# A change to a kernel

A Trainium2 kernel in raw Bass. Each change is traced through the code before it is run; then its result is given, and at the end why.

## The inputs

From the reference program:

~~~python
kernel_name = 'mk_flamingo_gated_d1_seqx_r8_8a0301'
~~~

The reference program's inputs, by name, type and shape:

~~~text
x: float32 [128, 64, 128]
ctx_1024: float32 [128, 64, 128]
g_xattn: float32 [1]
g_ffn: float32 [1]
L0_xattn_W_q: float32 [128, 128]
L0_xattn_b_q: float32 [128]
L0_xattn_W_k: float32 [128, 128]
L0_xattn_b_k: float32 [128]
L0_xattn_W_v: float32 [128, 128]
L0_xattn_b_v: float32 [128]
L0_xattn_W_o: float32 [128, 128]
L0_xattn_b_o: float32 [128]
L0_ffn_w_red: float32 [128, 16]
L0_ffn_wg: float32 [8, 16]
L0_ffn_W1: float32 [8, 128, 256]
L0_ffn_b1: float32 [8, 256]
L0_ffn_W2: float32 [8, 256, 128]
L0_ffn_b2: float32 [8, 128]
~~~

## The kernel

This version passes the check below. Parts that the changes do not touch are left out, as marked.

~~~python
from contextlib import ExitStack
import concourse.bass as bass
from concourse import mybir
ALU = mybir.AluOpType
ACT = mybir.ActivationFunctionType
F32 = mybir.dt.float32
BF16 = mybir.dt.bfloat16
U32 = mybir.dt.uint32
I32 = mybir.dt.int32
AX_X = mybir.AxisListType.X
P = 128
D = 128
H = 16
DK = D // H
S = 64
B = 128
N = B * S
CU = 4
CT = CU * P
NC = N // CT
NU = N // P
RT = 4
HI = H // RT
EPS = 1e-5
ISC = float(DK) ** -0.5
NE = 8
GD = 16
HID = 256
HH = HID // P
NT = (N + NE * (P - 1)) // P
RW = D + 16
NX = NE + 1
DX = D + NX
R_MEAN, R_RSTD, R_GATE, R_ID = DX - 1, DX, DX + 1, DX + 2
ROWS = N + P
NB = 16
LAG1, LAG2, LAGV, LAGO = 4, 10, 11, 12
GROUPS = [(0, 12), (12, 24), (24, 36), (36, 44), (44, 52), (52, 56), (56, 60), (60, 64)]
LAST, LISTED = len(GROUPS) - 1, 3
EARLY = GROUPS[LISTED][1]
T1 = (EARLY * P - NE * (P - 1)) // P
T2 = NT - T1
SLOTS = NU + LAGO
def route_slots(g):
    r = GROUPS[g][1]
    if g <= LISTED:
        return r + 12, r + 13, r + 14, r + 17, r + 18, r + (19 if g < LISTED else 18)
    if g < LAST - 1:
        return r + 11, r + 12, r + 12, r + 13, r + 14, r + 14
    return r + 11, r + 11, r + 11, r + 12, r + 12, r + 13
def gated_block(nc, x, ctx_in, g_xattn, g_ffn, W_q, b_q, W_k, b_k, W_v, b_v, W_o, b_o, w_red, wg, W1, b1, W2, b2, out):
    es = ExitStack()
    with es:
        def sb(name, shape, dt=F32):
            return es.enter_context(nc.sbuf_tensor(name, shape, dt))
        def pb(name, shape, dt=F32):
            return es.enter_context(nc.psum_tensor(name, shape, dt))
        def sem(name):
            return es.enter_context(nc.semaphore(name))
# ... lines 60 to 62 left out
        records = nc.dram_tensor("records", [NE * ROWS + P, RW], F32, kind="Internal").ap()
        b2_parts = nc.dram_tensor("b2_parts", [3, NE * D], BF16, kind="Internal").ap()
        ident = sb("ident", [P, P])
# ... lines 66 to 69 left out
        one, warm = sb("one", [1, 1]), sb("warm", [1, 1])
# ... lines 71 to 98 left out
        XR = sb("XR", [P, NU, RW])
        X = XR[:, :, 0:D]
        XC = [sb(f"XC{i}", [P, CU, D]) for i in range(3)]
        C = [sb(f"C{i}", [P, CU, D]) for i in range(2)]
# ... lines 103 to 109 left out
        cT, xwT = sb("cT", [P, CT]), sb("xwT", [P, P])
# ... lines 111 to 116 left out
        V = [sb(f"V{i}", [P, CU, H, 32]) for i in range(3)]
        mx = [sb(f"mx{i}", [P, RT, P // RT]) for i in range(2)]
        mS = [sb(f"mS{i}", [P, P], BF16) for i in range(2)]
        MD = [sb(f"MD{i}", [P, 2, P], BF16) for i in range(2)]
        PT = [sb(f"PT{i}", [P, H, S]) for i in range(2)]
        TV = sb("TV", [P, 2 * CU, 32])
        rec = sb("rec", [P, 2 * CU, 2])
        NV = sb("NV", [P, 2 * CU, 2, DK])
        OT = [sb(f"OT{i}", [P, P]) for i in range(2)]
# ... lines 126 to 133 left out
        eid, row = sb("eid", [P, NT], I32), sb("row", [P, NT], I32)
# ... lines 135 to 143 left out
        fx = [sb(f"fx{i}", [P, D]) for i in range(2)]
        fxT = [sb(f"fxT{i}", [P, P]) for i in range(2)]
        w1s = [sb(f"w1s{i}", [P, HID]) for i in range(2)]
        fgT = [sb(f"fgT{i}", [P, HH, P]) for i in range(2)]
        sc = pb("sc", [P, RT, 512])
        pv = pb("pv", [P, 512])
        m0, m1, m2 = (pb(n, [P, 512]) for n in ("m0", "m1", "m2"))
        x_in = [sem(f"x_in{i}") for i in range(3)]
        c_in = [sem(f"c_in{i}") for i in range(2)]
        qk_in, w_in = sem("qk_in"), sem("w_in")
        we_in, bp_out, bs_in, w1_in, w1_ok = (sem(n) for n in ("we_in", "bp_out", "bs_in", "w1_in", "w1_ok"))
        ident_ok, const_ok, zero_v, zero_p = sem("ident_ok"), sem("const_ok"), sem("zero_v"), sem("zero_p")
        pstep, one_ok = sem("pstep"), sem("one_ok")
# ... lines 157 to 165 left out
        q_ps, k_ps, v_ps = (sem(n) for n in ("q_ps", "k_ps", "v_ps"))
        qb_ok, qf_ok, kb_ok, kT_ok, v_ok = (sem(n) for n in ("qb_ok", "qf_ok", "kb_ok", "kT_ok", "v_ok"))
        kd_in = [sem(f"kd_in{i}") for i in range(2)]
        qd_in = [sem(f"qd_in{i}") for i in range(3)]
        md_ok = sem("md_ok")
        imask_ok, par_ok, bkp_ok = sem("imask_ok"), sem("par_ok"), sem("bkp_ok")
        s1_ps, mxa_ok, mx_ok, mT_ps, mS_ok, s2_ps, pt_ok = (sem(n) for n in ("s1_ps", "mxa_ok", "mx_ok", "mT_ps", "mS_ok", "s2_ps", "pt_ok"))
        pv_ps, tv_ok, rec_ok, nv_ok, ot_ok, x1_ok = (
            sem(n) for n in ("pv_ps", "tv_ok", "rec_ok", "nv_ok", "ot_ok", "x1_ok"))
        gsq_ok, gve_ok, g_pay, xw_ps, xwT_ok, xwt_ps, lgx_ok = (
            sem(n) for n in ("gsq_ok", "gve_ok", "g_pay", "xw_ps", "xwT_ok", "xwt_ps", "lgx_ok"))
        wt_ps, wt_ok, woc_ps, wox_ok, std_ok, peak_ok, lead_ok = (
            sem(n) for n in ("wt_ps", "wt_ok", "woc_ps", "wox_ok", "std_ok", "peak_ok", "lead_ok"))
# ... lines 179 to 186 left out
        NQK, NWI, NWE = 4, 9, 1 + NE
        def pv_turn(k):
            return k - LAGV + 1
        def block_of(t, b):
            return slice(32 * t, 32 * t + 32), slice(S * b, S * b + S)
        def tokens(n, b):
            u = n % CU
            return slice(P * u + S * b, P * u + S * b + S)
# ... lines 195 to 200 left out
        def first_of_four(i):
            return (i if i < T1 else i - T1) % 4 == 0
        def four(i):
            return range(i, min(i + 4, T1 if i < T1 else NT))
# ... lines 205 to 207 left out
            def load_x(c):
                sp.dma_start(XC[c % 3][:, :, :], x_t[:, CU * c:CU * c + CU]).then_inc(x_in[c % 3], 16)
            def load_c(c):
                sp.dma_start(C[c % 2][:, :, :], c_t[:, CU * c:CU * c + CU]).then_inc(c_in[c % 2], 16)
# ... lines 212 to 246 left out
            def next_loads(s):
                if s + 2 < NC:
                    sp.wait_ge(cT_ps, s + 1)
                    load_c(s + 2)
                if s + 3 < NC:
                    sp.wait_ge(xn_ok, s + 1)
                    sp.wait_ge(xb_ok, s + 1)
                    load_x(s + 3)
# ... lines 255 to 275 left out
            def record(i):
                q = i % NB
                if i >= NB:
                    sp.wait_ge(scat[q], 16 * (i // NB))
                if first_of_four(i):
                    row_of.update(zip(four(i), nc.values_load_multi_w_load_instructions(
                        row[0:1, four(i).start:four(i).stop], (mybir.EngineType.SP,), min_val=0, max_val=NE * ROWS,
                        skip_runtime_bounds_check_because="a count of rows, cut at the blank block's first")[1]))
                sp.dma_start(rr[q][:, :], records[bass.ds(row_of.pop(i), P), :]).then_inc(r_in[q], 16)
# ... lines 285 to 321 left out
            def with_bias(c):
                if c < 2:
                    pool.wait_ge(std_ok, 2)
                    nc.gpsimd.tensor_scalar(XR[:, CU * c:CU * c + CU, R_MEAN], XR[:, CU * c:CU * c + CU, R_MEAN], bmean[:, 1:2], None,
                                            ALU.add)
                nc.gpsimd.tensor_tensor(X[:, CU * c:CU * c + CU, :], XC[c % 3][:, :, :],
                                        tgbo[:, :].rearrange("p (o d) -> p o d", o=1).to_broadcast([P, CU, D]),
                                        ALU.add).then_inc(xb_ok, 1)
            def norm(c):
                deviation(c)
                pool.wait_ge(xT_ps, c)
                for u in range(CU):
                    i = nc.gpsimd.tensor_scalar(xn[:, u, :], XC[c % 3][:, u, :], mv[c % 2][:, u, 0:1], rstd[:, u:u + 1],
                                                ALU.subtract, ALU.mult)
                i.then_inc(xn_ok, 1)
                with_bias(c)
            def gate_norm(c):
                pool.wait_ge(gsq_ok, CU * c + CU)
                if c >= 1:
                    pool.wait_ge(g_pay, c)
                nc.gpsimd.tensor_scalar(gve[:, :], gsq[c % 2][:, :], 1.0 / D, EPS, ALU.mult, ALU.add).then_inc(gve_ok, 1)
                pool.wait_ge(gve_ok, c + 1)
                nc.gpsimd.tensor_tensor(XR[:, CU * c:CU * c + CU, R_RSTD], gve[:, :], mhalf[:, :], ALU.pow).then_inc(g_pay, 1)
            def fold_bias(half):
                pool.wait_ge(w1_in, 16 * 2 * NE)
                r = slice(NE // 2 * half, NE // 2 * half + NE // 2)
                nc.gpsimd.tensor_tensor(w1[:, r, :], w1[:, r, :], w1l[:, r, :], ALU.subtract).then_inc(w1_ok, 1)
            def send(first, last):
                for u in range(first, last):
                    for g in range(len(GROUPS)):
                        if u == GROUPS[g][0]:
                            pool.wait_ge(pos_ok, g + 1)
                            pool.wait_ge(gate_ok, g + 1)
                    nc.gpsimd.indirect_dma_start(out=records, out_offset=bass.IndirectOffsetOnAxis(ap=pos[:, u:u + 1], axis=0),
                                                 in_=XR[:, u, :], in_offset=None).then_inc(rec_out if u < EARLY else rec_late, 16)
# ... lines 357 to 387 left out
            def spread(c):
                pool.wait_ge(mS_ok, c + 1)
                if c == 0:
                    pool.wait_ge(imask_ok, 1)
                if c >= 2:
                    pool.wait_ge(s2_ps, CU * (c - 1))
                nc.gpsimd.tensor_tensor(MD[c % 2][:, :, :],
                                        mS[c % 2][:, :].rearrange("p (o t) -> p o t", o=1).to_broadcast([P, 2, P]),
                                        imask[:, :].rearrange("p (i o) -> p i o", o=1).to_broadcast([P, 2, P]),
                                        ALU.mult).then_inc(md_ok, 1)
# ... lines 398 to 423 left out
        def _(act):
# ... lines 425 to 431 left out
            def permuted(w, wp):
                nc.scalar.activation(wp[:, :].rearrange("p (t d i) -> p t d i", t=RT, d=DK),
                                     w[:, :].rearrange("p (t i d) -> p t d i", t=RT, d=DK), ACT.Copy).then_inc(perm_ok, 1)
            def permuted_biases():
                for i in range(2):
                    b_ = nc.scalar.activation(browp[:, i, :].rearrange("o (t d i) -> o t d i", t=RT, d=DK),
                                              brow[:, i, :].rearrange("o (t i d) -> o t d i", t=RT, d=DK), ACT.Copy)
                b_.then_inc(brow_ok, 1)
            permuted(wk, wkp)
            def bias_columns():
                act.wait_ge(bcol_ps, 1)
                nc.scalar.mul(b16[:, 0:1], m2[:, 0:1], ISC)
                nc.scalar.activation(b16[:, 1:2], m2[:, 1:2], ACT.Copy).then_inc(b16_ok, 1)
                act.wait_ge(b16_ok, 1)
                act.wait_ge(par_ok, 1)
                nc.scalar.activation(bkp[:, :], par[:, :], ACT.Copy, scale=b16[:, 1:2]).then_inc(bkp_ok, 1)
                act.wait_ge(bkp_ok, 1)
            def gate_exp(g):
                m = GROUPS[g][1] - GROUPS[g][0]
                act.wait_ge(diff_ok, g + 1)
                nc.scalar.activation(ey[:, 0:m, :], ex[:, 0:m, :], ACT.Exp).then_inc(ex_ok, 1)
            def gate_tanh(g):
                m = GROUPS[g][1] - GROUPS[g][0]
                act.wait_ge(diff_ok, g + 1)
                nc.scalar.activation(ey[:, 0:m, :], ex[:, 0:m, :], ACT.Tanh, scale=0.5).then_inc(ex_ok, 1)
            def squares(n):
                c, u = n // CU, n % CU
                act.wait_ge(x1_ok, n + 1)
                if n >= 1:
                    act.wait_ge(gsq_ok, n)
                if c >= 2 and u == 0:
                    act.wait_ge(g_pay, c - 1)
                nc.scalar.activation(dev2[:, :], X[:, n, :], ACT.Square, bias=XR[:, n, R_MEAN:R_MEAN + 1], scale=-1.0,
                                     accum_out=gsq[c % 2][:, u:u + 1]).then_inc(gsq_ok, 1)
            def reduced_weights():
                act.wait_ge(wgn_ps, 1)
                nc.scalar.activation(wredT[:, :], m2[0:GD, 0:P], ACT.Copy, accum_out=wmean[:, 0:1]).then_inc(wsum_ok, 1)
                act.wait_ge(wsum_ok, 1)
                nc.scalar.mul(wmean[:, 1:2], wmean[:, 0:1], -1.0 / D).then_inc(wsum_ok, 1)
                nc.scalar.activation(wgT[:, :], m2[0:GD, P:P + NE], ACT.Copy).then_inc(wgT_ok, 1)
                act.wait_ge(wsum_ok, 2)
                nc.scalar.activation(wredT[:, :], m2[0:GD, 0:P], ACT.Identity, bias=wmean[:, 1:2]).then_inc(wgT_ok, 1)
            def gate_weights_end():
                act.wait_ge(wc_ps, 1)
                nc.scalar.activation(wc[:, 0:NE], m2[:, 0:NE], ACT.Copy).then_inc(wc_ok, 1)
            def turned_weights():
                act.wait_ge(wt_ps, 1)
                nc.scalar.activation(wt[:, :, :].rearrange("p a c -> p (a c)"), pv[:, P:3 * P], ACT.Copy).then_inc(wt_ok, 1)
            def output_logits():
                act.wait_ge(woc_ps, 1)
                nc.scalar.activation(clog[:, :], pv[:, NX:2 * NX], ACT.Copy)
                nc.scalar.activation(wox[:, D:DX], pv[:, 0:NX], ACT.Copy).then_inc(wox_ok, 1)
            def turned_context(s):
                act.wait_ge(cT_ps, s + 1)
                if s >= 1:
                    act.wait_ge(v_ps, s)
                nc.scalar.activation(cT[:, :], m1[:, :], ACT.Copy).then_inc(cT_sb, 1)
            def keys(s):
                act.wait_ge(k_ps, s + 1)
                if s >= 1:
                    act.wait_ge(kd_in[(s - 1) % 2], 16 * HI * ((s - 1) // 2 + 1))
                nc.scalar.activation(kb[:, :], m1[:, :], ACT.Identity, bias=b16[:, 1:2]).then_inc(kb_ok, 1)
            def keys_turned(s):
                if s >= 3:
                    act.wait_ge(s2_ps, CU * (s - 2))
                for p in range(2):
                    i = nc.scalar.activation(kT[s % 3][:, :, :, p, :], m1[:, :].rearrange("r (u b k) -> r u b k", u=CU, b=2),
                                             ACT.Identity, bias=bkp[:, p:p + 1], scale=par[:, p:p + 1])
                i.then_inc(kT_ok, 1)
            def f_turned(k):
                act.wait_ge(f_tr, k + 1)
                if k >= 2:
                    act.wait_ge(f_h, k - 1)
                nc.scalar.activation(fxT[k % 2][:, :], sc[:, k % 2, 0:P], ACT.Copy).then_inc(f_xT, 1)
            def f_gelu(i):
                act.wait_ge(f_h, i + 1)
                if i >= 2:
                    act.wait_ge(f_o, i - 1)
                nc.scalar.activation(fgT[i % 2][:, :, :].rearrange("p m t -> p (m t)"), sc[:, 2 + i % 2, 0:HID],
                                     ACT.Gelu).then_inc(f_gT, 1)
            for k in range(SLOTS):
                s, j = k // CU, k % CU
                n = k - LAG2
                if 0 <= n < NU:
                    act.wait_ge(s2_ps, n + 1)
                    act.wait_ge(mxa_ok, min(k - LAG1 + 1, NU))
                    if n >= 2:
                        act.wait_ge(pv_ps, pv_turn(n - 2 + LAGV))
                    pt = PT[n % 2][:, :, :].rearrange("p (t i) q -> p t (i q)", t=RT)
                    nc.scalar.activation(pt[:, 0:2], sc[:, 0:2, 256:512], ACT.Exp)
                    act.wait_ge(mx_ok, min(k - LAG1 + 1, NU))
                    nc.scalar.activation(pt[:, 2:4], sc[:, 2:4, 256:512], ACT.Exp).then_inc(pt_ok, 1)
                if k == 7:
                    gate_weights_end()
                if k == 0:
                    turned_context(0)
                    permuted(wq, wqp)
                    permuted_biases()
                    bias_columns()
                    keys(0)
                if j == 0 and s < NC:
                    act.wait_ge(xT_ps, s + 1)
                    if s >= 2:
                        act.wait_ge(xw_ps, s - 1)
                    nc.scalar.activation(xT[s % 2][:, :], m0[:, :], ACT.Copy).then_inc(xT_sb, 1)
                if k == 0:
                    keys_turned(0)
# ... lines 539 to 546 left out
                if j == 2 and s < NC:
                    act.wait_ge(q_ps, s + 1)
                    if s >= 2:
                        act.wait_ge(s1_ps, CU * (s - 1))
                    nc.scalar.activation(qb[s % 2][:, :], m0[:, :], ACT.Identity, bias=b16[:, 0:1], scale=ISC).then_inc(qb_ok, 1)
                    if s >= 1:
                        act.wait_ge(qd_in[(s - 1) % 3], 16 * HI * ((s - 1) // 3 + 1))
                    nc.scalar.activation(Qf[:, :], m0[:, :], ACT.Identity, bias=b16[:, 0:1], scale=ISC).then_inc(qf_ok, 1)
                if j == 3 and s < NC:
                    act.wait_ge(v_ps, s + 1)
# ... lines 557 to 559 left out
                        act.wait_ge(pv_ps, pv_turn(CU * (s - 3) + CU - 1 + LAGV))
                    for p in range(2):
                        r = slice(S * p, S * p + S)
                        i = nc.scalar.activation(V[s % 3][r, :, :, DK * p:DK * p + DK].rearrange("p u h d -> p (u h) d"),
                                                 m1[r, :].rearrange("p (a d) -> p a d", d=DK), ACT.Copy)
                    i.then_inc(v_ok, 1)
                if j == 0 and 2 <= s < NC + 2:
                    act.wait_ge(mT_ps, s - 1)
                    if s >= 4:
                        act.wait_ge(md_ok, s - 3)
                    nc.scalar.activation(mS[s % 2][:, :], m2[:, 0:P], ACT.Copy, scale=-1.0).then_inc(mS_ok, 1)
                if j == 3 and 1 <= s < NC + 1:
                    act.wait_ge(xw_ps, s)
                    if s >= 2:
                        act.wait_ge(xwt_ps, s - 1)
                    nc.scalar.activation(xwT[:, :], m2[:, P:2 * P], ACT.Copy).then_inc(xwT_ok, 1)
                if k == 5:
                    reduced_weights()
                if k == 6:
                    turned_weights()
                if k == 10:
                    output_logits()
# ... lines 582 to 600 left out
        def _(dve):
            vc = [0]
            def link(i):
                vc[0] += 1
                i.then_inc(chain, 1)
                dve.wait_ge(chain, vc[0])
# ... lines 607 to 610 left out
            dve.wait_ge(ident_ok, 1)
            nc.vector.tensor_reduce(par[:, :], ident[:, :].rearrange("p (a l) -> p l a", l=2), AX_X, ALU.add).then_inc(par_ok, 1)
            nc.vector.memset(mx[0][:, :, :], 0.0)
            nc.vector.memset(mx[1][:, :, :], 0.0)
# ... lines 615 to 620 left out
            def stat(n):
                c, u = n // CU, n % CU
                if u == 0:
                    dve.wait_ge(x_in[c % 3], 16 * (c // 3 + 1))
                if c >= 1:
                    dve.wait_ge(mv_ok, n - CU + 1)
                nc.vector.bn_stats(st[:, u, :], XC[c % 3][:, u, :]).then_inc(st_ok, 1)
# ... lines 628 to 639 left out
            def norm(c):
                dve.wait_ge(rstd_ok, c + 1)
                if c >= 1:
                    dve.wait_ge(xT_ps, c)
                for u in range(CU):
                    i = nc.vector.tensor_scalar(xn[:, u, :], XC[c % 3][:, u, :], mv[c % 2][:, u, 0:1], rstd[:, u:u + 1],
                                                ALU.subtract, ALU.mult)
                i.then_inc(xn_ok, 1)
# ... lines 648 to 659 left out
            link(nc.vector.tensor_tensor(wg2[:, :], wgs[:, :], wgs[:, :], ALU.mult))
            nc.vector.tensor_reduce(nrm[:, 0:1], wg2[:, :], AX_X, ALU.add).then_inc(nrm_ok, 1)
            nc.vector.memset(Qd[1][:, :, :], 0.0).then_inc(zero_v, 1)
            norm(1)
            def bias_row():
                dve.wait_ge(bvo_ps, 1)
                link(nc.vector.tensor_tensor(tgbo[:, :], m2[:, 128:128 + D], bo[:, :], ALU.add))
                dve.wait_ge(tg_ok, 1)
                link(nc.vector.tensor_scalar(tgbo[:, :], tgbo[:, :], tg[:, 0:1], None, ALU.mult))
                link(nc.vector.tensor_reduce(bmean[:, 0:1], tgbo[:, :], AX_X, ALU.add))
                nc.vector.tensor_scalar_mul(bmean[:, 1:2], bmean[:, 0:1], 1.0 / D).then_inc(tgbo_ok, 1)
            def make_masks():
                with nc.allow_low_precision("zeros and ones"):
                    nc.vector.tensor_reduce(imask[:, :], ident[:, :].rearrange("p (a i l) -> p i a l", i=2, l=2),
                                            mybir.AxisListType.XY, ALU.add).then_inc(imask_ok, 1)
                link(nc.vector.tensor_reduce(usum[:, :].rearrange("p (a o) -> p a o", o=1),
                                             ident[:, :].rearrange("p (t a i) -> p a t i", t=RT, i=HI),
                                             mybir.AxisListType.XY, ALU.add))
                dve.wait_ge(par_ok, 1)
                link(nc.vector.tensor_tensor(upar[:, :, :], usum[:, 0:CU].rearrange("p (u o) -> p u o", o=1).to_broadcast([P, CU, 2]),
                                             par[:, :].rearrange("p (o l) -> p o l", o=1).to_broadcast([P, CU, 2]), ALU.mult))
                nc.vector.tensor_copy(usel[:, :, :, :].rearrange("p u l k -> p (u l) k"),
                                      upar[:, :, :].rearrange("p u (l o) -> p (u l) o", o=1).to_broadcast([P, 2 * CU, S])
                                      ).then_inc(sel_ok, 1)
            def v_sums(i):
                dve.wait_ge(hsel_ok, 1)
                dve.wait_ge(zero_p, i + 1)
                nc.vector.tensor_copy(V[i][:, :, :, 2 * DK:2 * DK + 2].rearrange("p u h r -> p (u h) r"),
                                      hsel[:, :].rearrange("p (o l) -> p o l", o=1).to_broadcast([P, CU * H, 2])
                                      ).then_inc(vden_ok, 1)
            def gate_weights():
                dve.wait_ge(nrm_ok, 2)
                link(nc.vector.tensor_scalar_max(nrm[:, 2:3], nrm[:, 1:2], 1e-4))
                link(nc.vector.reciprocal(nrm[:, 0:1], nrm[:, 2:3]))
                nc.vector.tensor_scalar(wgn[:, :], wgs[:, :], nrm[:, 0:1], None, ALU.mult).then_inc(wgn_ok, 1)
            def x_logits(c):
                dve.wait_ge(xwt_ps, c + 1)
                dve.wait_ge(mS_ok, c + 1)
                dve.wait_ge(std_ok, c + 1)
                nc.vector.tensor_tensor(XR[:, CU * c:CU * c + CU, D:D + NE],
                                        m2[:, 2 * P:3 * P].rearrange("p (u r) -> p u r", u=CU)[:, :, 0:NE],
                                        std[c % 3][:, :].rearrange("p (u o) -> p u o", o=1).to_broadcast([P, CU, NE]),
                                        ALU.mult).then_inc(lgx_ok, 1)
            def split_biases():
                dve.wait_ge(we_in, 16)
                link(nc.vector.tensor_copy(bhl[:, 0, :], bw[:, :]))
                link(nc.vector.tensor_tensor(br[:, 0, :], bw[:, :], bhl[:, 0, :], ALU.subtract))
                link(nc.vector.tensor_copy(bhl[:, 1, :], br[:, 0, :]))
                link(nc.vector.tensor_tensor(br[:, 1, :], br[:, 0, :], bhl[:, 1, :], ALU.subtract))
                nc.vector.tensor_copy(bhl[:, 2, :], br[:, 1, :]).then_inc(bhl_ok, 1)
            def wide(ap, m):
                return ap.rearrange("p (u o) -> p u o", o=1).to_broadcast([P, m, NE])
            def per_expert(ap, m):
                return ap.rearrange("p (o e) -> p o e", o=1).to_broadcast([P, m, NE])
            def route_peak(g):
                f, l = GROUPS[g]
                m = l - f
                e_, c_ = ex[:, 0:m, :], col[:, :, 0:m]
                dve.wait_ge(x1_ok, l)
                link(nc.vector.tensor_tensor(e_, XR[:, f:l, D:D + NE], per_expert(clog[:, 0:NE], m), ALU.add))
                nc.vector.tensor_reduce(c_[:, 0], e_, AX_X, ALU.max).then_inc(peak_ok, 1)
            def route_lead(g):
                m = GROUPS[g][1] - GROUPS[g][0]
                e_, k_, c_ = ex[:, 0:m, :], ky[:, 0:m, :], col[:, :, 0:m]
                dve.wait_ge(peak_ok, g + 1)
                link(nc.vector.tensor_tensor(e_, e_, wide(c_[:, 0], m), ALU.subtract))
                nc.vector.scalar_tensor_tensor(out=k_, in0=e_, scalar=0.0, in1=per_expert(rank[:, :], m), op0=ALU.is_equal,
                                               op1=ALU.mult).then_inc(lead_ok, 1)
            def route_pick(g):
                f, l = GROUPS[g]
                m = l - f
                k_, c_ = ky[:, 0:m, :], col[:, :, 0:m]
                dve.wait_ge(lead_ok, g + 1)
                link(nc.vector.tensor_reduce(c_[:, 1], k_, AX_X, ALU.max))
                nc.vector.tensor_tensor(oh[:, f:l, :], k_, wide(c_[:, 1], m), ALU.is_equal).then_inc(oh_ok, 1)
            def route_count(g, counts):
                m = GROUPS[g][1] - GROUPS[g][0]
                start = base[g - 1] if g else ebase
                dve.wait_ge(cnt_ps, g + 1)
                nc.vector.tensor_tensor(base[g][:, :], counts[:, m * NE:(m + 1) * NE], start[:, :], ALU.add)
                nc.vector.tensor_tensor(ky[:, 0:m, :], counts[:, 0:m * NE].rearrange("p (u e) -> p u e", e=NE),
                                        per_expert(start[:, :], m), ALU.add).then_inc(cnt_rd, 1)
            def route_place(g):
                f, l = GROUPS[g]
                m = l - f
                e_, k_ = ex[:, 0:m, :], ky[:, 0:m, :]
                dve.wait_ge(cnt_rd, g + 1)
                link(nc.vector.tensor_tensor(k_, k_, oh[:, f:l, :], ALU.mult))
                with nc.allow_low_precision("whole numbers"):
                    nc.vector.tensor_reduce(pos[:, f:l], k_, AX_X, ALU.add).then_inc(pos_ok, 1)
                dve.wait_ge(g_pay, l // CU)
                nc.vector.tensor_tensor(e_, e_, XR[:, f:l, R_RSTD:R_RSTD + 1].to_broadcast([P, m, NE]), ALU.mult).then_inc(diff_ok, 1)
# ... lines 752 to 764 left out
            def running(a, b):
                w = 1
                while w < NE:
                    nc.vector.tensor_copy(tl[:, b, 0:w], tl[:, a, 0:w])
                    link(nc.vector.tensor_tensor(tl[:, b, w:NE], tl[:, a, w:NE], tl[:, a, 0:NE - w], ALU.add))
                    a, b, w = b, a, 2 * w
                return a
            def whole(ap, up):
                link(nc.vector.tensor_single_scalar(ti[:, 1, :], ap, 7, ALU.arith_shift_right))
                link(nc.vector.tensor_copy(tl[:, up, :], ti[:, 1, :]))
            def tile_experts(first, count, ends):
                cm = cmpt[:, 0:count, :]
                link(nc.vector.tensor_tensor(cm, ends.rearrange("p (o e) -> p o e", o=1).to_broadcast([P, count, NE]),
                                             tile_no[:, 0:count].rearrange("p (t o) -> p t o", o=1).to_broadcast([P, count, NE]),
                                             ALU.is_le))
                link(nc.vector.tensor_reduce(rsum[:, 0:count], cm, AX_X, ALU.add))
                nc.vector.tensor_scalar_min(eid[:, first:first + count], rsum[:, 0:count], float(NE - 1)).then_inc(eid_ok, 1)
            def tile_rows(first, count, jumps, shift):
                cm = cmpt[:, 0:count, :]
                link(nc.vector.tensor_tensor(cm, cm, jumps.rearrange("p (o e) -> p o e", o=1).to_broadcast([P, count, NE]),
                                             ALU.mult))
                link(nc.vector.tensor_scalar(rowf[:, 0:count], tile_no[:, 0:count], float(P), shift, ALU.mult, ALU.add))
                dve.wait_ge(eid_ok, 1 if first == 0 else 2)
                link(nc.vector.tensor_reduce(rsum[:, 0:count], cm, AX_X, ALU.add))
                link(nc.vector.tensor_tensor(rowf[:, 0:count], rowf[:, 0:count], rsum[:, 0:count], ALU.add))
                nc.vector.tensor_scalar_min(row[:, first:first + count], rowf[:, 0:count], float(NE * ROWS)).then_inc(row_ok, 1)
# ... lines 791 to 830 left out
            def f_norm(i):
                q, p = i % NB, i % 2
                dve.wait_ge(r_in[q], 16 * (i // NB) + 16)
                if i >= 2:
                    dve.wait_ge(f_tr, i - 1)
                nc.vector.tensor_scalar(fx[p][:, 0:D - 1], rr[q][:, 0:D - 1], rr[q][:, R_MEAN:R_MEAN + 1], rr[q][:, R_RSTD:R_RSTD + 1],
                                        ALU.subtract, ALU.mult).then_inc(f_xn, 1)
            e_of = {}
            def f_weights(i):
                if first_of_four(i):
                    dve.wait_ge(eid_ok, 1 if i < T1 else 2)
                    e_of.update(zip(four(i), nc.values_load_multi_w_load_instructions(
                        eid[0:1, four(i).start:four(i).stop], (mybir.EngineType.DVE,), min_val=0, max_val=NE - 1,
# ... lines 844 to 850 left out
            for k in range(SLOTS):
                s, j = k // CU, k % CU
                n = k - LAG1
                if 0 <= n < NU:
                    c, u = n // CU, n % CU
                    dve.wait_ge(s1_ps, n + 1)
                    if c >= 2 and u == 0:
                        dve.wait_ge(mT_ps, c - 1)
                    for t, done in ((0, mxa_ok), (2, mx_ok)):
                        nc.vector.tensor_reduce(mx[c % 2][:, t:t + 2, HI * u:HI * u + HI],
                                                sc[:, t:t + 2, 0:256].rearrange("p t (i k) -> p t i k", i=HI),
                                                AX_X, ALU.max).then_inc(done, 1)
                n = k - LAGV
                if 0 <= n < NU:
                    dve.wait_ge(pv_ps, pv_turn(k))
                    nc.vector.transpose(TV[:, :, :].rearrange("p a r -> p (a r)"), pv[:, 0:2 * P]).then_inc(tv_ok, 1)
                n = k - LAGO
                if 0 <= n < NU:
                    dve.wait_ge(pv_ps, pv_turn(k))
                    dve.wait_ge(xb_ok, n // CU + 1)
                    dve.wait_ge(lgx_ok, n // CU + 1)
                    nc.vector.scalar_tensor_tensor(out=XR[:, n, 0:DX], in0=pv[:, 2 * P:2 * P + DX], scalar=tg[:, 0:1], in1=XR[:, n, 0:DX],
                                                   op0=ALU.mult, op1=ALU.add).then_inc(x1_ok, 1)
# ... lines 874 to 883 left out
                                            ALU.mult).then_inc(nv_ok, 1)
                if 2 * CU <= k + 7 < NU:
                    stat(k + 7)
                if 0 <= n < NU:
                    dve.wait_ge(nv_ok, n + 1)
                    nc.vector.transpose(OT[n % 2][:, :], NV[:, :, :, :].rearrange("p a l d -> p (a l d)")).then_inc(ot_ok, 1)
                if j == 1 and 2 <= s < NC + 2:
                    x_logits(s - 2)
                if k == 1:
                    gate_weights()
                    make_masks()
                if k == 2:
                    bias_row()
                if 5 <= k < 7:
# ... lines 898 to 924 left out
            def f_end(i):
                q = i % NB
                dve.wait_ge(f_o, i + 1)
                if i >= NB:
                    dve.wait_ge(scat[q], 16 * (i // NB))
                nc.vector.scalar_tensor_tensor(out=fo[q][:, :], in0=(m0, m1)[i % 2][:, 0:D], scalar=rr[q][:, R_GATE:R_GATE + 1],
                                               in1=rr[q][:, 0:D], op0=ALU.mult, op1=ALU.add).then_inc(f_out, 1)
# ... lines 932 to 951 left out
        def _(pe):
            def setup_attention():
                pe.wait_ge(brow_ok, 1)
                pe.wait_ge(pstep, 1)
                for g in range(2):
                    i = nc.tensor.matmul(m2[:, g:g + 1], browp[0:1, g, :], one[0:1, 0:1], start=True, stop=True)
                i.then_inc(bcol_ps, 1)
            def setup_out():
                pe.wait_ge(bvb_ok, 1)
                pe.wait_ge(b16_ok, 1)
                nc.tensor.matmul(m2[:, 128:128 + D], bvb[:, :], wox[:, 0:D], start=True, stop=True).then_inc(bvo_ps, 1)
            def setup_gate():
                pe.wait_ge(w_in, 16 * NWI)
                pe.wait_ge(tgbo_ok, 1)
                nc.tensor.transpose(m2[0:GD, 0:P], wred[:, :], ident[:, :])
                pe.wait_ge(wgn_ok, 1)
                nc.tensor.transpose(m2[0:GD, P:P + NE], wgn[:, :], ident[0:NE, 0:NE]).then_inc(wgn_ps, 1)
            def setup_turn():
                nc.tensor.transpose(pv[:, P:2 * P], wox[:, 0:D], ident[:, :])
                nc.tensor.transpose(pv[:, 2 * P:3 * P], tgbo[:, :], ident[:, :]).then_inc(wt_ps, 1)
            def setup_logits():
                pe.wait_ge(wt_ok, 1)
                pe.wait_ge(wc_ok, 1)
                for a in range(2):
                    i = nc.tensor.matmul(pv[:, NX * a:NX * a + NX], wt[:, a, :], wc[:, 0:NX], start=True, stop=True,
                                         skip_group_check=True)
                i.then_inc(woc_ps, 1)
            def setup_gate_end():
                pe.wait_ge(wgT_ok, 2)
                nc.tensor.matmul(m2[:, 0:NE], wredT[:, :], wgT[:, :], start=True, stop=True).then_inc(wc_ps, 1)
            def scores2(n):
                c, u = n // CU, n % CU
                for t in range(RT):
                    r = slice(32 * t, 32 * t + 32)
                    nc.tensor.matmul(sc[:, t, 256:512].rearrange("p (b i q) -> p i b q", b=2, i=2),
                                     usel[r, u, :, :].rearrange("r l k -> r (l k)"),
                                     MD[c % 2][r, :, :].rearrange("r i (b q) -> r i b q", b=2),
                                     start=True, stop=False, skip_group_check=True)
                for b in range(2):
                    for t in range(RT):
                        r = slice(32 * t, 32 * t + 32)
                        m = nc.tensor.matmul(sc[:, t, 256 + P * b:256 + P * b + P].rearrange("p (i q) -> p i q", i=2),
                                             kT[c % 3][r, u, b, :, :].rearrange("r l k -> r (l k)"),
                                             Qd[c % 3][r, :, tokens(n, b)], start=False, stop=True, skip_group_check=True)
                m.then_inc(s2_ps, 1)
            def scores1(n):
                c = n // CU
                for t in range(RT):
                    for b in range(2):
                        r, o = block_of(t, b)
                        m = nc.tensor.matmul(sc[o, t, 0:256].rearrange("p (i k) -> p i k", i=HI),
                                             qb[c % 2][r, tokens(n, b)], Kd[c % 2][r, :, tokens(n, b)],
                                             start=True, stop=True, skip_group_check=True)
                m.then_inc(s1_ps, 1)
            def peaks(k):
                n = k - LAG1
                if 0 <= n < NU:
                    c = n // CU
                    if n % CU == 0:
                        pe.wait_ge(qb_ok, c + 1)
                        pe.wait_ge(kd_in[c % 2], 16 * HI * (c // 2 + 1))
                    if n:
                        pe.wait_ge(mx_ok, n)
                    scores1(n)
            def scores(k):
                n = k - LAG2
                if 0 <= n < NU:
                    c = n // CU
                    if n % CU == 0:
                        pe.wait_ge(md_ok, c + 1)
                        pe.wait_ge(kT_ok, c + 1)
                        pe.wait_ge(qd_in[c % 3], 16 * HI * (c // 3 + 1))
                    if n == 0:
                        pe.wait_ge(sel_ok, 1)
                        pe.wait_ge(wc_ok, 1)
                    else:
                        pe.wait_ge(pt_ok, n)
                    pe.wait_ge(mx_ok, min(k - LAG1, NU))
                    scores2(n)
            def count(g, o):
                f, l = GROUPS[g]
                m = l - f
                pe.wait_ge(oh_ok, g + 1)
                nc.tensor.matmul(o[:, 0:m * NE], tri[:, :], oh[:, f:l, :].rearrange("p u e -> p (u e)"), start=True, stop=False,
                                 skip_group_check=True)
                for u in range(m):
                    i = nc.tensor.matmul(o[:, (u + 1) * NE:(m + 1) * NE].rearrange("p (w e) -> p w e", e=NE), ones[:, :],
                                         oh[:, f + u:f + u + 1, :].to_broadcast([P, m - u, NE]), start=False, stop=(u == m - 1),
                                         skip_group_check=True)
                i.then_inc(cnt_ps, 1)
            def values(k):
# ... lines 1043 to 1046 left out
                if no >= 1:
                    pe.wait_ge(x1_ok, min(no, NU))
                last = None
                if 0 <= n < NU:
                    c, u = n // CU, n % CU
                    pe.wait_ge(pt_ok, n + 1)
                    if u == 0:
                        pe.wait_ge(v_ok, c + 1)
# ... lines 1055 to 1070 left out
                    last.then_inc(pv_ps, 1)
            def x_logits(c):
                pe.wait_ge(xT_sb, c + 1)
                pe.wait_ge(wc_ok, 1)
                if c >= 1:
                    pe.wait_ge(lgx_ok, c)
                for u in range(CU):
                    i = nc.tensor.matmul(m2[32 * u:32 * u + 32, P:2 * P], wc[:, :], xT[c % 2][:, P * u:P * u + P],
                                         start=True, stop=True, skip_group_check=True)
                i.then_inc(xw_ps, 1)
            def context(s):
                pe.wait_ge(c_in[s % 2], 16 * (s // 2 + 1))
                if s >= 1:
                    pe.wait_ge(v_ok, s)
                for u in range(CU):
                    i = nc.tensor.transpose(m1[:, P * u:P * u + P], C[s % 2][:, u, :], ident[:, :])
                i.then_inc(cT_ps, 1)
            def keys(s):
                pe.wait_ge(cT_sb, s + 1)
                if s == 0:
                    pe.wait_ge(perm_ok, 1)
                nc.tensor.matmul(m1[:, :], wkp[:, :], cT[:, :], start=True, stop=True).then_inc(k_ps, 1)
            def f_rows(k):
                pe.wait_ge(f_xn, k + 1)
                nc.tensor.transpose(sc[:, k % 2, 0:P], fx[k % 2][:, :], ident[:, :]).then_inc(f_tr, 1)
            def f_hidden(k):
                p = k % 2
                pe.wait_ge(f_xT, k + 1)
                pe.wait_ge(f_w, k + 1)
                for m in range(HH):
                    i = nc.tensor.matmul(sc[:, 2 + p, P * m:P * m + P],
                                         w1s[p][:, P * m:P * m + P],
                                         fxT[p][:, :], start=True, stop=True, skip_group_check=True)
                i.then_inc(f_h, 1)
            pe.wait_ge(ident_ok, 1)
            for k in range(SLOTS):
                s, j = k // CU, k % CU
                scores(k)
                peaks(k)
                if k == SLOTS - 1:
                    f_hidden(0)
                    f_rows(1)
                values(k)
                if k == SLOTS - 2:
                    f_rows(0)
                if j == 3 and 1 <= s < NC + 1:
                    x_logits(s - 1)
                if j == 0 and s < NC:
                    if s == 0:
                        context(0)
                        keys(0)
                        setup_attention()
                    pe.wait_ge(xn_ok, s + 1)
                    if s >= 1:
                        pe.wait_ge(qf_ok, s)
                    for u in range(CU):
                        i = nc.tensor.transpose(m0[:, P * u:P * u + P], xn[:, u, :], ident[:, :])
                    i.then_inc(xT_ps, 1)
                    if s >= 1:
                        context(s)
                if j == 0 and 2 <= s < NC + 2:
                    pe.wait_ge(xwT_ok, s - 1)
                    nc.tensor.transpose(m2[:, 2 * P:3 * P], xwT[:, :], ident[:, :]).then_inc(xwt_ps, 1)
                    pe.wait_ge(mx_ok, CU * (s - 1))
                    nc.tensor.transpose(m2[:, 0:P], mx[s % 2][:, :, :].rearrange("p t r -> p (t r)"),
                                        ident[:, :]).then_inc(mT_ps, 1)
                if j == 1 and 1 <= s < NC:
                    keys(s)
                if j == 2 and s < NC:
                    pe.wait_ge(xT_sb, s + 1)
                    if s == 0:
                        pe.wait_ge(perm_ok, 2)
                    if k - 1 in count_at:
                        pe.wait_ge(cnt_rd, count_at[k - 1] + 1)
                    nc.tensor.matmul(m0[:, :], wqp[:, :], xT[s % 2][:, :], start=True, stop=True).then_inc(q_ps, 1)
                if j == 3 and s < NC:
                    pe.wait_ge(kb_ok, s + 1)
# ... lines 1148 to 1165 left out
                if k in count_at:
                    pe.wait_ge(xT_sb, min(s + 1, NC))
                    pe.wait_ge(qf_ok, min(s, NC))
                    count(count_at[k], m0)
            pe.wait_ge(eid_ok, 1)
# ... lines 1171 to 1173 left out
            def f_expert(k):
                e_of[k] = nc.values_load(eid[0:1, k:k + 1], (mybir.EngineType.PE,), min_val=0, max_val=NE - 1,
                                         skip_runtime_bounds_check_because="a count of experts, cut at the last one")
# ... lines 1177 to 1206 left out
_INS = ["x", "ctx_1024", "g_xattn", "g_ffn", "L0_xattn_W_q", "L0_xattn_b_q", "L0_xattn_W_k", "L0_xattn_b_k",
        "L0_xattn_W_v", "L0_xattn_b_v", "L0_xattn_W_o", "L0_xattn_b_o", "L0_ffn_w_red", "L0_ffn_wg",
        "L0_ffn_W1", "L0_ffn_b1", "L0_ffn_W2", "L0_ffn_b2"]
def kernel(**inputs):
# ... lines 1211 to 1216 left out
    for name in _INS:
        a = _np.ascontiguousarray(inputs[name])
        arrays[f"in_{name}"] = a
        args.append(nc.dram_tensor(f"in_{name}", a.shape, _mybir.dt.from_np(a.dtype), kind="ExternalInput").ap())
    args.append(nc.dram_tensor("out_0", (B, S, D), F32, kind="ExternalOutput").ap())
# ... lines 1222 to 1225 left out
~~~

## The check

Each version is built for the chip and then run in the instruction-level simulator with its race detector on. The run must end, and the outputs must be finite and agree with the reference within bounds. A version can fail by a data race, a semaphore race, a deadlock, NaN or inf, wrong values, a read of memory that it has not written, or a refusal by the build. The simulator fills memory that was never written with NaN and refuses most reads of bytes that still belong to an earlier tile.

## Change 1, to the kernel above

~~~diff
--- before.py
+++ after.py
@@ -147,7 +147,9 @@
         fgT = [sb(f"fgT{i}", [P, HH, P]) for i in range(2)]
         sc = pb("sc", [P, RT, 512])
         pv = pb("pv", [P, 512])
-        m0, m1, m2 = (pb(n, [P, 512]) for n in ("m0", "m1", "m2"))
+        m0, m1 = (pb(n, [P, 512]) for n in ("m0", "m1"))
+        hi = pb("hi", [P, 2, 256])
+        m2, m2x = sc[:, 2, 0:256], sc[:, 3, 0:P]
         x_in = [sem(f"x_in{i}") for i in range(3)]
         c_in = [sem(f"c_in{i}") for i in range(2)]
         qk_in, w_in = sem("qk_in"), sem("w_in")
@@ -169,7 +171,8 @@
         qd_in = [sem(f"qd_in{i}") for i in range(3)]
         md_ok = sem("md_ok")
         imask_ok, par_ok, bkp_ok = sem("imask_ok"), sem("par_ok"), sem("bkp_ok")
-        s1_ps, mxa_ok, mx_ok, mT_ps, mS_ok, s2_ps, pt_ok = (sem(n) for n in ("s1_ps", "mxa_ok", "mx_ok", "mT_ps", "mS_ok", "s2_ps", "pt_ok"))
+        s1_ps, mxa_ok, mx_ok, mT_ps, mS_ok, s2_ps, pth_ok, pt_ok, s1h_ps = (
+            sem(n) for n in ("s1_ps", "mxa_ok", "mx_ok", "mT_ps", "mS_ok", "s2_ps", "pth_ok", "pt_ok", "s1h_ps"))
         pv_ps, tv_ok, rec_ok, nv_ok, ot_ok, x1_ok = (
             sem(n) for n in ("pv_ps", "tv_ok", "rec_ok", "nv_ok", "ot_ok", "x1_ok"))
         gsq_ok, gve_ok, g_pay, xw_ps, xwT_ok, xwt_ps, lgx_ok = (
@@ -514,15 +517,24 @@
                 n = k - LAG2
                 if 0 <= n < NU:
                     act.wait_ge(s2_ps, n + 1)
-                    act.wait_ge(mxa_ok, min(k - LAG1 + 1, NU))
                     if n >= 2:
                         act.wait_ge(pv_ps, pv_turn(n - 2 + LAGV))
                     pt = PT[n % 2][:, :, :].rearrange("p (t i) q -> p t (i q)", t=RT)
-                    nc.scalar.activation(pt[:, 0:2], sc[:, 0:2, 256:512], ACT.Exp)
-                    act.wait_ge(mx_ok, min(k - LAG1 + 1, NU))
-                    nc.scalar.activation(pt[:, 2:4], sc[:, 2:4, 256:512], ACT.Exp).then_inc(pt_ok, 1)
+                    nc.scalar.activation(pt[:, 2:4], sc[:, 2:4, 256:512], ACT.Exp).then_inc(pth_ok, 1)
+                    act.wait_ge(mxa_ok, min(k - LAG1 + 1, NU))
+                    nc.scalar.activation(pt[:, 0:2], sc[:, 0:2, 256:512], ACT.Exp).then_inc(pt_ok, 1)
                 if k == 7:
                     gate_weights_end()
+                if j == 0 and 2 <= s < NC + 2:
+                    act.wait_ge(mT_ps, s - 1)
+                    if s >= 4:
+                        act.wait_ge(md_ok, s - 3)
+                    nc.scalar.activation(mS[s % 2][:, :], m2[:, 0:P], ACT.Copy, scale=-1.0).then_inc(mS_ok, 1)
+                if j == 3 and 1 <= s < NC + 1:
+                    act.wait_ge(xw_ps, s)
+                    if s >= 2:
+                        act.wait_ge(xwt_ps, s - 1)
+                    nc.scalar.activation(xwT[:, :], m2[:, P:2 * P], ACT.Copy).then_inc(xwT_ok, 1)
                 if k == 0:
                     turned_context(0)
                     permuted(wq, wqp)
@@ -563,16 +575,6 @@
                         i = nc.scalar.activation(V[s % 3][r, :, :, DK * p:DK * p + DK].rearrange("p u h d -> p (u h) d"),
                                                  m1[r, :].rearrange("p (a d) -> p a d", d=DK), ACT.Copy)
                     i.then_inc(v_ok, 1)
-                if j == 0 and 2 <= s < NC + 2:
-                    act.wait_ge(mT_ps, s - 1)
-                    if s >= 4:
-                        act.wait_ge(md_ok, s - 3)
-                    nc.scalar.activation(mS[s % 2][:, :], m2[:, 0:P], ACT.Copy, scale=-1.0).then_inc(mS_ok, 1)
-                if j == 3 and 1 <= s < NC + 1:
-                    act.wait_ge(xw_ps, s)
-                    if s >= 2:
-                        act.wait_ge(xwt_ps, s - 1)
-                    nc.scalar.activation(xwT[:, :], m2[:, P:2 * P], ACT.Copy).then_inc(xwT_ok, 1)
                 if k == 5:
                     reduced_weights()
                 if k == 6:
@@ -694,10 +696,11 @@
                 nc.vector.tensor_scalar(wgn[:, :], wgs[:, :], nrm[:, 0:1], None, ALU.mult).then_inc(wgn_ok, 1)
             def x_logits(c):
                 dve.wait_ge(xwt_ps, c + 1)
-                dve.wait_ge(mS_ok, c + 1)
+                if CU * (c + 2) >= LAG2:
+                    dve.wait_ge(pth_ok, CU * (c + 2) - LAG2 + 1)
                 dve.wait_ge(std_ok, c + 1)
                 nc.vector.tensor_tensor(XR[:, CU * c:CU * c + CU, D:D + NE],
-                                        m2[:, 2 * P:3 * P].rearrange("p (u r) -> p u r", u=CU)[:, :, 0:NE],
+                                        m2x.rearrange("p (u r) -> p u r", u=CU)[:, :, 0:NE],
                                         std[c % 3][:, :].rearrange("p (u o) -> p u o", o=1).to_broadcast([P, CU, NE]),
                                         ALU.mult).then_inc(lgx_ok, 1)
             def split_biases():
@@ -856,14 +859,15 @@
                     dve.wait_ge(s1_ps, n + 1)
                     if c >= 2 and u == 0:
                         dve.wait_ge(mT_ps, c - 1)
-                    for t, done in ((0, mxa_ok), (2, mx_ok)):
+                    for t, src, done in ((0, sc[:, 0:2, 0:256], mxa_ok), (2, hi[:, :, :], mx_ok)):
                         nc.vector.tensor_reduce(mx[c % 2][:, t:t + 2, HI * u:HI * u + HI],
-                                                sc[:, t:t + 2, 0:256].rearrange("p t (i k) -> p t i k", i=HI),
-                                                AX_X, ALU.max).then_inc(done, 1)
+                                                src.rearrange("p t (i k) -> p t i k", i=HI), AX_X, ALU.max).then_inc(done, 1)
                 n = k - LAGV
                 if 0 <= n < NU:
                     dve.wait_ge(pv_ps, pv_turn(k))
                     nc.vector.transpose(TV[:, :, :].rearrange("p a r -> p (a r)"), pv[:, 0:2 * P]).then_inc(tv_ok, 1)
+                if j == 0 and 2 <= s < NC + 2:
+                    x_logits(s - 2)
                 n = k - LAGO
                 if 0 <= n < NU:
                     dve.wait_ge(pv_ps, pv_turn(k))
@@ -887,8 +891,6 @@
                 if 0 <= n < NU:
                     dve.wait_ge(nv_ok, n + 1)
                     nc.vector.transpose(OT[n % 2][:, :], NV[:, :, :, :].rearrange("p a l d -> p (a l d)")).then_inc(ot_ok, 1)
-                if j == 1 and 2 <= s < NC + 2:
-                    x_logits(s - 2)
                 if k == 1:
                     gate_weights()
                     make_masks()
@@ -994,16 +996,17 @@
                                              kT[c % 3][r, u, b, :, :].rearrange("r l k -> r (l k)"),
                                              Qd[c % 3][r, :, tokens(n, b)], start=False, stop=True, skip_group_check=True)
                 m.then_inc(s2_ps, 1)
-            def scores1(n):
+            def scores1(n, tiles):
                 c = n // CU
-                for t in range(RT):
+                for t in tiles:
                     for b in range(2):
                         r, o = block_of(t, b)
-                        m = nc.tensor.matmul(sc[o, t, 0:256].rearrange("p (i k) -> p i k", i=HI),
+                        to = sc[o, t, 0:256] if t < 2 else hi[o, t - 2, :]
+                        m = nc.tensor.matmul(to.rearrange("p (i k) -> p i k", i=HI),
                                              qb[c % 2][r, tokens(n, b)], Kd[c % 2][r, :, tokens(n, b)],
                                              start=True, stop=True, skip_group_check=True)
-                m.then_inc(s1_ps, 1)
-            def peaks(k):
+                return m
+            def peaks_first(k):
                 n = k - LAG1
                 if 0 <= n < NU:
                     c = n // CU
@@ -1012,9 +1015,17 @@
                         pe.wait_ge(kd_in[c % 2], 16 * HI * (c // 2 + 1))
                     if n:
                         pe.wait_ge(mx_ok, n)
-                    scores1(n)
+                    scores1(n, (2,)).then_inc(s1h_ps, 1)
+            def peaks(k):
+                n = k - LAG1
+                if 0 <= n < NU:
+                    if n and k < LAG2:
+                        pe.wait_ge(mxa_ok, n)
+                    scores1(n, (0, 1))
+                    pe.wait_ge(s1h_ps, n + 1)
+                    scores1(n, (3,)).then_inc(s1_ps, 1)
             def scores(k):
-                n = k - LAG2
+                n, s, j = k - LAG2, k // CU, k % CU
                 if 0 <= n < NU:
                     c = n // CU
                     if n % CU == 0:
@@ -1026,7 +1037,12 @@
                         pe.wait_ge(wc_ok, 1)
                     else:
                         pe.wait_ge(pt_ok, n)
-                    pe.wait_ge(mx_ok, min(k - LAG1, NU))
+                    if j == 1 or n == 0:
+                        pe.wait_ge(mS_ok, min(s - 1, NC))
+                        pe.wait_ge(lgx_ok, min(s - 1, NC))
+                    if j == 0:
+                        pe.wait_ge(xwT_ok, min(s - 1, NC))
+                    pe.wait_ge(mxa_ok, min(k - LAG1, NU))
                     scores2(n)
             def count(g, o):
                 f, l = GROUPS[g]
@@ -1074,6 +1090,8 @@
                 pe.wait_ge(wc_ok, 1)
                 if c >= 1:
                     pe.wait_ge(lgx_ok, c)
+                if CU * c + 2 * CU - 1 >= LAG2:
+                    pe.wait_ge(pth_ok, CU * c + 2 * CU - LAG2)
                 for u in range(CU):
                     i = nc.tensor.matmul(m2[32 * u:32 * u + 32, P:2 * P], wc[:, :], xT[c % 2][:, P * u:P * u + P],
                                          start=True, stop=True, skip_group_check=True)
@@ -1105,6 +1123,7 @@
             pe.wait_ge(ident_ok, 1)
             for k in range(SLOTS):
                 s, j = k // CU, k % CU
+                peaks_first(k)
                 scores(k)
                 peaks(k)
                 if k == SLOTS - 1:
@@ -1115,6 +1134,14 @@
                     f_rows(0)
                 if j == 3 and 1 <= s < NC + 1:
                     x_logits(s - 1)
+                if j == 0 and 2 <= s < NC + 2:
+                    pe.wait_ge(xwT_ok, s - 1)
+                    if k >= LAG2:
+                        pe.wait_ge(pth_ok, k - LAG2 + 1)
+                    nc.tensor.transpose(m2x, xwT[:, :], ident[:, :]).then_inc(xwt_ps, 1)
+                    pe.wait_ge(mx_ok, CU * (s - 1))
+                    nc.tensor.transpose(m2[:, 0:P], mx[s % 2][:, :, :].rearrange("p t r -> p (t r)"),
+                                        ident[:, :]).then_inc(mT_ps, 1)
                 if j == 0 and s < NC:
                     if s == 0:
                         context(0)
@@ -1128,12 +1155,6 @@
                     i.then_inc(xT_ps, 1)
                     if s >= 1:
                         context(s)
-                if j == 0 and 2 <= s < NC + 2:
-                    pe.wait_ge(xwT_ok, s - 1)
-                    nc.tensor.transpose(m2[:, 2 * P:3 * P], xwT[:, :], ident[:, :]).then_inc(xwt_ps, 1)
-                    pe.wait_ge(mx_ok, CU * (s - 1))
-                    nc.tensor.transpose(m2[:, 0:P], mx[s % 2][:, :, :].rearrange("p t r -> p (t r)"),
-                                        ident[:, :]).then_inc(mT_ps, 1)
                 if j == 1 and 1 <= s < NC:
                     keys(s)
                 if j == 2 and s < NC:
~~~

### Trace

1. The hunks, in order.
 - PSUM: `m2` stops being a tensor. `hi` [P,2,256] is new, `m2 = sc[:, 2, 0:256]`, and `m2x = sc[:, 3, 0:P]`.
 - Semaphores: `pth_ok` and `s1h_ps` are added.
 - ACT exp: tiles 2,3 go first and increment `pth_ok`. Tiles 0,1 follow after `mxa_ok` and increment `pt_ok`. The `mx_ok` wait goes.
 - ACT `mS` and `xwT` copies move up, to just after the exps.
 - DVE `x_logits`: the `mS_ok` wait becomes `pth_ok`, the source becomes `m2x`, and the call moves from j==1 to j==0, after the TV transpose.
 - DVE maxima: tiles 2,3 are read from `hi`.
 - PE `scores1` takes a tile list. `peaks_first` does tile 2 before `scores`; `peaks` does 0,1, then 3.
 - PE `scores` gains waits on `mS_ok`, `lgx_ok`, `xwT_ok`, and `mxa_ok` in place of `mx_ok`.
 - PE `x_logits` gains a `pth_ok` wait. The xwT and mx transposes move ahead of the `xn_ok` wait.

2. Space and shapes. `sc` takes 4 banks; `pv`, `m0`, `m1` and `hi` take one each (2*256*4 = 2048 bytes): 8 banks, as before. The printed uses of `m2` reach column 255 at most: `m2[:, 128:128 + D]`, `m2[0:GD, P:P + NE]`, `m2[..., P:2 * P]`. The old 2P:3P block is now `m2x`, 128 columns. `hi[o, t - 2, :]` is [64,256], split as 4 by 64, which matches the moving operand. Uses of `m2` in left-out lines cannot be checked.

3. Can two row tiles write `hi` at once? Tile 2 uses rows 64..95 and tile 3 rows 96..127, both into one bank. The Trainium skill's PSUM page leaves this ordering to software. `pe.wait_ge(s1h_ps, n + 1)` stands before `scores1(n, (3,))`, and the increment sits on tile 2's last matmul. Tile 2 of the next unit waits `mx_ok` n, which follows `s1_ps`. Both directions are closed.

4. Maxima against the next write. At k=4 (n=0) nothing earlier exists. At k=5, `peaks_first` waits `mx_ok` 1 and `peaks` waits `mxa_ok` 1. From k=10, `scores` waits `mxa_ok` min(k-4,64), which equals n for the peaks of that slot; the last peaks are at k=67, where scores still run (k to 73). DVE waits `s1_ps` n+1, put on the last matmul; the skill's TensorE page gives matmuls program-order completion, so tiles 0,1,2 are covered too.

5. Bank 2: who meets whom? Writers are setup, `x_logits` (k=4s+3), the mx transpose (k=4s), `scores2` tile 2 (each slot from 10) and, from k=75, `f_hidden`. Readers are all ACT once setup is over.
 - k=7: `x_logits(0)` waits `wc_ok`, set after ACT's last printed setup read of `m2`.
 - k=8: the mx transpose waits `xwT_ok` 1, so the copy of the row block is finished.
 - k=10: n==0, so `scores` waits `mS_ok` min(1,16)=1.
 - k=11: `x_logits(1)` needs CU*1+8-10=2, so `pth_ok` 2; unit k-10=1 is read. Matches.
 - k=12: `scores` waits `xwT_ok` 2; the transposes wait `pth_ok` 3, unit 2.
 - k=13: j==1 waits `mS_ok` 2.
 - k=67: `pth_ok` 58, unit 57. k=68: `xwT_ok` 16, `pth_ok` 59. k=69: `mS_ok` 16. k=72: min(17,16)=16, reachable.
Each PE write follows the preceding ACT read by a semaphore. The same waits finish `scores2` before a full-row matmul enters the bank.

6. Bank 3: DVE's read of `m2x` is new here beside ACT. At k=12 PE waits `pth_ok` 3 and writes `m2x`; DVE waits `xwt_ps` 2 and `pth_ok` 12-10+1=3. ACT's next read of bank 3, at k=13, needs `s2_ps` 4, and `scores(13)` waits `lgx_ok` 2 first. So neither PE nor ACT meets the DVE read. At k=8 no scores have run; k=10 waits `lgx_ok` 1. Dropping `mS_ok` is sound, since `mS` reads bank 2 and `m2x` is bank 3.

7. Banks 0 and 1: the low exp waits `mxa_ok` k-3, so DVE has finished both banks and the slot's tile 0,1 matmuls are over. `scores(k+1)` waits `pt_ok`, which the low exp now carries, so PE waits for it. The high exp is ahead of it on ACT, a strict FIFO queue. Does the missing `mx_ok` wait matter? DVE no longer reads banks 2,3 for maxima, only `hi`.

8. Written bits. `scores2` starts each bank with `start=True` and finishes its `start=False` matmuls before any transpose or `x_logits` is issued on PE. A later `start=True` in bank 2 or 3 clears bits only; the exp results are already read by `pth_ok`. The reverse, `scores2` clearing beside `m2` data, changes no bytes, and those blocks do not accumulate. Closed.

9. Does the moved code close a cycle? At k=12:
 - PE: `peaks_first` needs `mx_ok` 8 from DVE slot 11. `scores` needs `xwT_ok` 2 from ACT slot 11 and `pt_ok` 2.
 - ACT slot 11: `xwT` needs `xw_ps` 2, which PE issues in slot 11 before `values` of slot 12; that needs `pth_ok` 2, from the exp earlier on ACT in the same slot.
 - ACT slot 12: the high exp needs `s2_ps` 3 and `pv_ps` pv_turn(11); then `mS` needs `mT_ps` 2, issued on PE before `xn_ok`.
 - DVE slot 12: TV needs values(12), then `xwt_ps` 2, which PE issues after values(12). The x1 add comes afterwards, and the printed start of `values` asks only `x1_ok` min(no,NU), earlier units if `no` is k-LAGO; its assignment is left out.
No cycle appears. k=7: `gate_weights_end` precedes the moved `xwT`, so `x_logits(0)` gets `wc_ok`.

10. `peaks_first` waits `qb_ok` and `kd_in` before `scores(k)`. For k=4c+4, qb came at slot 4c+2; the DMA-issuing lines are left out, yet Kd reuse hangs on older maxima matmuls and Qd reuse would need scores through unit 4c-9, issued by slot 4c+1. No dependence on this slot's scores is shown.

11. Moved data and the tail. `xwT` reuse still waits `xwt_ps`; `mS` still waits `md_ok`. `mx` reuse waits `mT_ps`. `std_ok` c+1 is asked one slot earlier; its producer is left out, but chunk c's deviation serves the norm at slot 4c, well before 4c+8. `f_hidden(0)` at k=75 writes bank 2 after the last exp (k=73): values(74) waits `pt_ok` 64.

12. Weighing. No fault follows from the printed lines. The riskiest new access is DVE's read of `m2x` in bank 3 beside ACT's exp and PE's scores; `pth_ok` on one side and `lgx_ok` at j==1 on the other close it. What remains is unseen code that may use `m2` beyond 256 columns or issue order in left-out lines. The forecast is a pass.

Verdict before the run: it passes the check (chance of passing: 83 in 100).

### Result

The version passed the check. It also gave the right result on a Trainium2 chip.

## Why change 1 passed

A near version failed with a data race:

~~~text
PsumBankConflict: PSUM bank conflict (core 0): PE WRITE(hi) and the earlier PE WRITE(hi) both use PSUM bank 7, partitions 0-31, and nothing orders them: the earlier instruction is PE instruction #126 and engine PE is only synchronized with PE instructions through #124. PSUM collision: two Tensor Engine matmuls from different row tiles (stationary operands at SBUF partitions 64 and 96, tiling mode 32x64) write the same PSUM bank quadrant (partitions 0-63 and 0-63) without ordering. The PE array runs different row tiles of one tiling mode concurrently; on trn2 this is NRT error 1004 (PSUM_COLLISION) at 4 or more fp32 columns per matmul and silently wrong sums at 1-2 columns.
[cut]
~~~

From that version to this one:

~~~diff
--- before.py
+++ after.py
@@ -1020,9 +1020,9 @@
                 n = k - LAG1
                 if 0 <= n < NU:
-                    if k < LAG2:
-                        pe.wait_ge(s1h_ps, n + 1)
-                        if n:
-                            pe.wait_ge(mxa_ok, n)
-                    scores1(n, (0, 1, 3)).then_inc(s1_ps, 1)
+                    if n and k < LAG2:
+                        pe.wait_ge(mxa_ok, n)
+                    scores1(n, (0, 1))
+                    pe.wait_ge(s1h_ps, n + 1)
+                    scores1(n, (3,)).then_inc(s1_ps, 1)
             def scores(k):
                 n, s, j = k - LAG2, k // CU, k % CU
@@ -1039,6 +1039,6 @@
                         pe.wait_ge(pt_ok, n)
                     if j == 1 or n == 0:
-                        pe.wait_ge(mS_ok, s - 1)
-                        pe.wait_ge(lgx_ok, s - 1)
+                        pe.wait_ge(mS_ok, min(s - 1, NC))
+                        pe.wait_ge(lgx_ok, min(s - 1, NC))
                     if j == 0:
                         pe.wait_ge(xwT_ok, min(s - 1, NC))
~~~

The easiest break is the shared bank `hi`. `hi[o, t - 2, :]` puts tile 2 (stationary rows 64 to 95) and tile 3 (rows 96 to 127) into one PSUM bank. Each `b` sends both to the same 64 output partitions.

The deciding rule is on the Trainium skill's PSUM page and in the message: different row tiles of one tiling mode may not write one bank quadrant at once, and software must order them. Issue order on PE does not.

Here `peaks_first` puts `then_inc(s1h_ps, 1)` on tile 2's last matmul. `peaks` issues tiles 0 and 1, then `pe.wait_ge(s1h_ps, n + 1)`, then tile 3. The increment comes once per unit, so n + 1 is exact in every slot. The next unit's tile 2 waits `mx_ok` n, which DVE raises after `s1_ps`.

The near version had that wait only under `if k < LAG2`, then ran `scores1(n, (0, 1, 3))`. From slot 10 its tile 3 had no wait on tile 2, and none of the printed waits in `scores` covers that tile. The message reports such a pair: two PE writes of `hi` in bank 7, stationary operands at partitions 64 and 96, the earlier being #126 with PE synchronized only through #124. It gives no slot; slot 10 is likely the first. The near version on a chip: not run.

The trace in hindsight. Step 3 decided it: it asked whether two row tiles write `hi` at once and closed that with the wait the near version lacked from slot 10. Its riskiest access in step 12, DVE's read of `m2x`, is a different one, but that is also closed by `pth_ok` and `lgx_ok`.



Some parts rest on left-out lines: any further use of `m2` (step 2), the start of `values` (steps 9 and 11), the loads behind `kd_in` and `qd_in` (step 10), and the producer of `std_ok` (step 11). The simulator pass settles these for the simulator, and the reported correct chip result agrees.

To carry over. When two matmul row tiles of one tiling mode are moved into one PSUM bank quadrant, check that a wait that covers the first tile's last matmul, or an explicit drain, stands before the second tile's first in every slot, including those past a condition such as `k < LAG2`.
